# A change to a kernel

A Trainium2 kernel in raw Bass. Each change is traced through the code before it is run; then its result is given, and at the end why.

## The inputs

From the reference program:

~~~python
kernel_name = 'mk_xattn_seq_d1_seqx_r4_342eec'
_drawn_inputs = setup_inputs
def setup_inputs(seed: int=0):
    np.random.seed(seed)
    _w = jnp.asarray
    def _rec_inputs():
        import jax
        import jax.numpy as jnp
        _rk = jax.random.key(seed)
        x = 7.22e-05 + 1 * jax.random.normal(jax.random.fold_in(_rk, 1), (2, 512, 256), jnp.float32)
        _lenS = 512 - jax.random.randint(jax.random.fold_in(_rk, 7), (2,), 0, max(1, 512 // 4) + 1, jnp.int32)
        _lenS2 = 1024 - jax.random.randint(jax.random.fold_in(_rk, 8), (2,), 0, max(1, 1024 // 4) + 1, jnp.int32)
        _ctx_1024P = jax.random.normal(jax.random.fold_in(_rk, 11), (2, 16, 256), jnp.float32)
        _ctx_1024c = jax.random.dirichlet(jax.random.fold_in(_rk, 511), 0.3 * jnp.ones((16,), jnp.float32), (2, 1024))
        _ctx_1024t = jnp.einsum('bsk,bkd->bsd', _ctx_1024c, _ctx_1024P)
        _ctx_1024t = _ctx_1024t * jax.lax.rsqrt(jnp.mean(jnp.square(_ctx_1024t)) + 1e-12) * 0.953939
        ctx_1024 = 4.13588e-05 + 0.999923 * (_ctx_1024t + 0.3 * jax.random.normal(jax.random.fold_in(_rk, 611), (2, 1024, 256), jnp.float32))
        return (x, ctx_1024)
    x, ctx_1024 = _rec_inputs()
    def _L0_xattn_setup():
        import jax, jax.numpy as jnp
        import numpy as np
        N_HEAD, M_DIM, K_DIM, V_DIM = (16, 256, 64, 64)
        LN_EPS = 1e-05
        key = jax.random.key(seed)
        ks = jax.random.split(key, 10)
        B, L = (4, 512)
        q = jax.random.normal(ks[0], (B, L, M_DIM), dtype=jnp.float32)
        k = jax.random.normal(ks[1], (B, L, M_DIM), dtype=jnp.float32)
        v = jax.random.normal(ks[2], (B, L, M_DIM), dtype=jnp.float32)
        s = 1.0 / np.sqrt(M_DIM)
        W_qs = jax.random.normal(ks[3], (M_DIM, N_HEAD * K_DIM), dtype=jnp.float32) * s
        W_ks = jax.random.normal(ks[4], (M_DIM, N_HEAD * K_DIM), dtype=jnp.float32) * s
        W_vs = jax.random.normal(ks[5], (M_DIM, N_HEAD * V_DIM), dtype=jnp.float32) * s
        fc_w = jax.random.normal(ks[6], (N_HEAD * V_DIM, M_DIM), dtype=jnp.float32) * (1.0 / np.sqrt(N_HEAD * V_DIM))
        fc_b = jnp.zeros((M_DIM,), dtype=jnp.float32)
        ln_g = jnp.ones((M_DIM,), dtype=jnp.float32)
        ln_b = jnp.zeros((M_DIM,), dtype=jnp.float32)
        return {'q': q, 'k': k, 'v': v, 'W_qs': W_qs, 'W_ks': W_ks, 'W_vs': W_vs, 'fc_w': fc_w, 'fc_b': fc_b, 'ln_g': ln_g, 'ln_b': ln_b}
    _L0_xattn_all = _L0_xattn_setup()
    _L0_xattn_in = {k: v for k, v in _L0_xattn_all.items() if k in ('W_qs', 'W_ks', 'W_vs', 'fc_w', 'fc_b', 'ln_g', 'ln_b')}
    del _L0_xattn_all
    return {'x': x, 'ctx_1024': ctx_1024, 'L0_xattn_W_qs': _L0_xattn_in['W_qs'], 'L0_xattn_W_ks': _L0_xattn_in['W_ks'], 'L0_xattn_W_vs': _L0_xattn_in['W_vs'], 'L0_xattn_fc_w': _L0_xattn_in['fc_w'], 'L0_xattn_fc_b': _L0_xattn_in['fc_b'], 'L0_xattn_ln_g': _L0_xattn_in['ln_g'], 'L0_xattn_ln_b': _L0_xattn_in['ln_b']}
def setup_inputs(seed=0):
    import zlib
    import numpy as np
    out = dict(_drawn_inputs(seed))
    spreads = {'L0_xattn_fc_b': (0.0, 0.1), 'L0_xattn_ln_g': (1.0, 0.2), 'L0_xattn_ln_b': (0.0, 0.1)}
    factors = {}
    for name, (base, spread) in spreads.items():
        noise = np.random.default_rng([zlib.crc32(name.encode()), seed]).standard_normal(out[name].shape)
        drawn = base * np.exp(spread * noise) if base else spread * noise
        out[name] = jnp.asarray(drawn.astype(out[name].dtype))
    for name, factor in factors.items():
        out[name] = (out[name] * factor).astype(out[name].dtype)
    return out
~~~

## The kernel

This version passes the check below.

~~~python
import concourse.bass as bass
from concourse import mybir
from contextlib import ExitStack
F32 = mybir.dt.float32
F32R = mybir.dt.float32r
ALU = mybir.AluOpType
ACT = mybir.ActivationFunctionType
AX = mybir.AxisListType
P = 128
B, LQ, LK, D = 2, 512, 1024, 256
HEADS, DH = 16, 64
CC = D // P
PAIRS = HEADS // 2
PHASES = B * PAIRS
QT = LQ // P
KT = LK // P
RUNS = KT // 2
SWEEPS = 2 * QT
FIRST = SWEEPS
EXTRA = 3
GROUPS = PHASES // 2
SCALE = float(DH) ** -0.5
EPS = 1e-5
PRODUCTS = ((0, 0), (0, 1), (1, 0))
TURNS = CC + 2 * CC
PAIR, SINGLE, HEADS = (0, 1), (2,), (3,)
LAST = PHASES - 1
def prepares(n):
    return n + 2 if n + 2 < PHASES else None
def values_of(n):
    return n // 2 + 1 if n // 2 + 1 < GROUPS else None
def turns_second(n):
    return 1 <= n <= TURNS // 2
def sweeps_of(run):
    sweeps = [FIRST + 3 * run + i for i in range(3)] if run < EXTRA else [2 * run + FIRST + EXTRA + i for i in range(2)]
    return [s for s in sweeps if s < SWEEPS * PHASES]
def uses_in_order():
    order = [(("turn", 0, g), (g % 3,)) for g in range(QT)]
    order += [(("q", 0), (1,)), (("turn", 0, 4), (2,)), (("turn", 0, 5), (0,))]
    order += [(("k", 0, 0), HEADS), (("k", 0, 1), (2,))]
    order += [(("v", 0, j), (j % 2,)) for j in range(QT)]
    order += [(("q", 1), (2,)), (("max", 0), (0,)), (("k", 1, 0), (1,))]
    for n in range(PHASES):
        runs = [sweeps_of(RUNS * n + r) for r in range(RUNS)]
        pairs = [[(("sweep", s), PAIR) for s in sweeps] for sweeps in runs]
        order += pairs[0][:2]
        if n == 0:
            order += [(("k", 1, 1), SINGLE)]
        if prepares(n):
            order += [(("q", n + 2), (0,) if n == 0 else SINGLE), (("k", n + 2, 0), (1,) if n == 0 else (0,))]
        if turns_second(n):
            order += [(("turn", 1, 2 * (n - 1)), (1,))]
        if prepares(n):
            order += [(("k", n + 2, 1), SINGLE)]
        order += pairs[0][2:] + pairs[1][:2]
        if n:
            order += [(("den", n - 1), SINGLE)]
        order += pairs[1][2:] + pairs[2][:2]
        if values_of(n):
            order += [(("v", values_of(n), 2 * (n % 2)), SINGLE)]
        if turns_second(n):
            order += [(("turn", 1, 2 * (n - 1) + 1), (0,))]
        if values_of(n):
            order += [(("v", values_of(n), 2 * (n % 2) + 1), (1,))]
        if n >= 2:
            order += [(("out", n - 2, 0), (0,)), (("out", n - 2, 1), SINGLE)]
        order += pairs[2][2:] + pairs[3]
    order += [(("out", LAST - 1, 0), (0,)), (("out", LAST - 1, 1), (1,)), (("den", LAST), SINGLE)]
    return order + [(("out", LAST, t), (t % 2,)) for t in range(QT)]
ORDER = uses_in_order()
PLACE = dict(ORDER)
USE = {key: i for i, key in enumerate(key for key, _ in ORDER if key[0] != "sweep")}
def uses_before():
    holder, before = {}, {}
    for key, banks in ORDER:
        before[key] = sorted({holder[i] for i in banks if i in holder})
        holder.update((i, key) for i in banks)
    return before
BEFORE = uses_before()
def build(nc, x, ctx_in, W_qs, W_ks, W_vs, fc_w, fc_b, ln_g, ln_b, out):
    stack = ExitStack()
    with stack:
        def sb(name, shape, dt=F32):
            return stack.enter_context(nc.sbuf_tensor(name, shape, dt))
        def pb(name, width=512):
            return stack.enter_context(nc.psum_tensor(name, [P, width], F32))
        def sem(name):
            return stack.enter_context(nc.semaphore(name))
        xT = [sb(f"xT_{part}", [P, CC, B * LQ], F32R) for part in ("hi", "lo")]
        cT = [sb(f"cT_{part}", [P, CC, B * LK], F32R) for part in ("hi", "lo")]
        ctx_raw = sb("ctx_raw", [P, B * KT, D])
        wqk_raw = sb("wqk_raw", [P, 2, CC, P])
        wqk = [[sb(f"wqk{s}_{part}", [P, 2, CC, P], F32R) for part in ("hi", "lo")] for s in range(2)]
        wv_raw = sb("wv_raw", [P, CC, 2 * P])
        wv = [sb(f"wv_{part}", [P, CC, 2 * P], F32R) for part in ("hi", "lo")]
        wo_raw = sb("wo_raw", [P, D])
        wo = [sb(f"wo_{part}", [P, D], F32R) for part in ("hi", "lo")]
        fcb_row, g_row, b_row = (sb(s, [P, D]) for s in ("fcb_row", "g_row", "b_row"))
        q = [[sb(f"q{s}_{part}", [P, LQ], F32R) for part in ("hi", "lo")] for s in range(3)]
        k = [[sb(f"k{s}_{part}", [P, LK], F32R) for part in ("hi", "lo")] for s in range(3)]
        v = [sb(f"v{s}", [P, KT, 2 * P]) for s in range(2)]
        probs = [sb(f"probs{s}", [P, 2, LQ]) for s in range(4)]
        ksum = [sb(f"ksum{s}", [P, 2, LQ]) for s in range(2)]
        piece = [sb(f"piece{s}", [P, 2, 2, QT]) for s in range(2)]
        negmax = sb("negmax", [P, 2 * QT], F32R)
        negmax_wide = sb("negmax_wide", [P, P])
        negrow = sb("negrow", [P, QT, P], F32R)
        mask = sb("mask", [P, QT, P])
        seed = [sb(f"seed{s}", [P, 2, LQ]) for s in range(2)]
        o_raw = sb("o_raw", [P, LQ])
        den = sb("den", [P, LQ])
        o_norm = sb("o_norm", [P, LQ])
        o_part = [sb(f"o_{part}", [P, LQ], F32R) for part in ("hi", "lo")]
        y = sb("y", [P, B * QT, D])
        ident = sb("ident", [P, P])
        ones = sb("ones", [P, DH])
        eps = sb("eps", [P, 1])
        power = sb("power", [P, 1])
        ones_r = sb("ones_r", [P, P], F32R)
        stats = sb("stats", [P, B * QT, 6])
        meanvar = sb("meanvar", [P, B * QT, 2])
        rstd = sb("rstd", [P, B * QT])
        st = [pb(f"st{i}", 1024) for i in range(2)]
        heads = pb("heads")
        pair = pb("pair", 1024)
        single = pb("single")
        def st_bank(i, head):
            return st[i][:, head * 512:(head + 1) * 512]
        def bank(key):
            at = PLACE[key]
            if at == HEADS:
                return heads
            return single if at == SINGLE else pair[:, at[0] * 512:(at[-1] + 1) * 512]
        def sweep_banks(s):
            return st[s % 2] if s < FIRST else pair
        x_in = [sem(f"x_in{b}") for b in range(B)]
        ctx_loaded = [sem(f"ctx_loaded{i}") for i in range(2 * B)]
        fcb_in, wqk_in, wv_in, wo_in, gb_in, stored = (
            sem(s) for s in ("fcb_in", "wqk_in", "wv_in", "wo_in", "gb_in", "stored"))
        consts_zero, consts = sem("consts_zero"), sem("consts")
        ones_set = sem("ones_set")
        neg_zero, wide_done = sem("neg_zero"), sem("wide_done")
        y_init = sem("y_init")
        wqk_hi, wqk_split = sem("wqk_hi"), sem("wqk_split")
        wv_hi, wv_split = sem("wv_hi"), sem("wv_split")
        wo_hi, wo_split = sem("wo_hi"), sem("wo_split")
        aux_done = sem("aux_done")
        turned_hi, turned_lo = sem("turned_hi"), sem("turned_lo")
        qk_hi, qk_lo = sem("qk_hi"), sem("qk_lo")
        v_kept = sem("v_kept")
        sweep_done, piece_done = sem("sweep_done"), sem("piece_done")
        neg_done, negrow_done = sem("neg_done"), sem("negrow_done")
        max_stored, seed_in, seeded = sem("max_stored"), sem("seed_in"), sem("seeded")
        st_done, exp_done = sem("st_done"), sem("exp_done")
        ksum_done, ksum_last = sem("ksum_done"), sem("ksum_last")
        heads_done, heads_kept, den_kept = sem("heads_done"), sem("heads_kept"), sem("den_kept")
        recip_done, norm_done = sem("recip_done"), sem("norm_done")
        o_hi, o_lo = sem("o_hi"), sem("o_lo")
        y_done = sem("y_done")
        stats_done, var_done = sem("stats_done"), sem("var_done")
        var_eps, rstd_done = sem("var_eps"), sem("rstd_done")
        centred, ln_done = sem("centred"), sem("ln_done")
        ADDS = KT - 1
        def summed(c):
            n, kt = divmod(c, KT)
            return (ksum_last, max(kt, 1)) if n == LAST else (ksum_done, ADDS * n + max(kt, 1))
        def emptied(key):
            kind, n = key[0], key[1]
            return {
                "turn": lambda: (turned_lo, TURNS * n + key[2] + 1),
                "q": lambda: (qk_lo, 3 * n + 1),
                "k": lambda: (qk_lo, 3 * n + 2 + key[2]),
                "v": lambda: (v_kept, QT * n + key[2] + 1),
                "den": lambda: (den_kept, n + 1),
                "out": lambda: (y_done, 2 * n + key[2] + 1),
                "max": lambda: (negrow_done, n + 1),
                "sweep": lambda: (piece_done, n + 1),
            }[kind]()
        maxima = [nc.dram_tensor(f"maxima{i}", (2 * QT * P,), F32, kind="Internal").ap() for i in range(2)]
        block = stack.enter_context(nc.Block())
        @block.sync
        def _(eng):
            def load_wqk(n):
                at = n % PAIRS * P
                for i, src in enumerate((W_qs, W_ks)):
                    eng.dma_start(wqk_raw[:, i, :, :], src.rearrange("(c p) n -> p c n", p=P)
                                  [:, :, at:at + P]).then_inc(wqk_in, 16)
            def load_wv(g):
                at = g % (GROUPS // B) * 2 * P
                eng.dma_start(wv_raw[:, :, :], W_vs.rearrange("(c p) n -> p c n", p=P)
                              [:, :, at:at + 2 * P]).then_inc(wv_in, 16)
            def load_wo(n):
                at = n % PAIRS * P
                eng.dma_start(wo_raw[:, :], fc_w[at:at + P, :]).then_inc(wo_in, 16)
            def load_x(b):
                eng.dma_start(y[:, b * QT:(b + 1) * QT, :],
                              x[b].rearrange("(p t) d -> p t d", t=QT)).then_inc(x_in[b], 16)
            def load_ctx(b, half):
                t = half * KT // 2
                eng.dma_start(ctx_raw[:, b * KT + t:b * KT + t + KT // 2, :],
                              ctx_in[b].rearrange("(p t) d -> p t d", t=KT)[:, t:t + KT // 2, :]) \
                    .then_inc(ctx_loaded[2 * b + half], 16)
            def row(tile, src):
                return eng.dma_start(tile[:, :], src.rearrange("(a n) -> a n", a=1).broadcast_to([P, D]))
            def spread_max(n):
                eng.wait_ge(neg_done, n + 1)
                eng.dma_start(maxima[n % 2].rearrange("(h t p) -> p h t", h=2, t=QT),
                              negmax[:, :].bitcast(F32), allow_slow_non_contiguous=True).then_inc(max_stored, 16)
                eng.wait_ge(max_stored, 16 * (n + 1))
                eng.dma_start(seed[n % 2][:, :, :].rearrange("p h q -> p (h q)"),
                              maxima[n % 2].rearrange("(a n) -> a n", a=1).broadcast_to([P, 2 * LQ])) \
                    .then_inc(seed_in, 16)
            load_wqk(0)
            load_ctx(0, 1)
            load_wv(0)
            row(fcb_row, fc_b).then_inc(fcb_in, 16)
            load_wo(0)
            for n in range(1, 3):
                eng.wait_ge(wqk_split, n)
                load_wqk(n)
            load_x(1)
            load_ctx(1, 0)
            load_ctx(1, 1)
            row(g_row, ln_g).then_inc(gb_in, 16)
            row(b_row, ln_b).then_inc(gb_in, 16)
            spread_max(0)
            for n in range(PHASES):
                if n % 2 == 0 and n // 2 + 1 < GROUPS:
                    eng.wait_ge(wv_split, n // 2 + 1)
                    load_wv(n // 2 + 1)
                if n + 3 < PHASES:
                    eng.wait_ge(wqk_split, n + 3)
                    load_wqk(n + 3)
                if n >= 2:
                    eng.wait_ge(wo_split, n - 1)
                    load_wo(n - 1)
                if n + 1 < PHASES:
                    spread_max(n + 1)
            eng.wait_ge(wo_split, LAST)
            load_wo(LAST)
            out_tiles = [out[b].rearrange("(p t) d -> p t d", t=QT) for b in range(B)]
            eng.wait_ge(ln_done, QT)
            eng.dma_start(out_tiles[0], y[:, 0:QT, :]).then_inc(stored, 16)
            for t in range(QT):
                eng.wait_ge(ln_done, QT + t + 1)
                eng.dma_start(out_tiles[1][:, t, :], y[:, QT + t, :]).then_inc(stored, 16)
            eng.wait_ge(stored, 16 * (1 + QT))
        @block.gpsimd
        def _(eng):
            eng.memset(ident[:, :], 0.0).then_inc(consts_zero, 1)
            eng.wait_ge(consts_zero, 1)
            eng.affine_select(out=ident[:, :], in_=ident[:, :], compare_op=ALU.not_equal, fill=1.0, base=0,
                              pattern=[[-1, P]], channel_multiplier=1).then_inc(consts, 1)
            eng.memset(eps[:, :], EPS)
            eng.memset(power[:, :], -0.5)
            def split_wqk(n):
                eng.wait_ge(wqk_in, 32 * (n + 1))
                hi, lo = wqk[n % 2]
                eng.tensor_copy(hi[:, :, :, :], wqk_raw[:, :, :, :]).then_inc(wqk_hi, 1)
                eng.wait_ge(wqk_hi, n + 1)
                eng.tensor_tensor(lo[:, :, :, :], wqk_raw[:, :, :, :], hi[:, :, :, :].bitcast(F32),
                                  ALU.subtract).then_inc(wqk_split, 1)
            def split_wv(g):
                eng.wait_ge(wv_in, 16 * (g + 1))
                eng.tensor_copy(wv[0][:, :, :], wv_raw[:, :, :]).then_inc(wv_hi, 1)
                eng.wait_ge(wv_hi, g + 1)
                eng.tensor_tensor(wv[1][:, :, :], wv_raw[:, :, :], wv[0][:, :, :].bitcast(F32),
                                  ALU.subtract).then_inc(wv_split, 1)
            def split_wo(n):
                eng.wait_ge(wo_in, 16 * (n + 1))
                eng.tensor_copy(wo[0][:, :], wo_raw[:, :]).then_inc(wo_hi, 1)
                eng.wait_ge(wo_hi, n + 1)
                eng.tensor_tensor(wo[1][:, :], wo_raw[:, :], wo[0][:, :].bitcast(F32),
                                  ALU.subtract).then_inc(wo_split, 1)
            def start_y(b):
                eng.wait_ge(aux_done, USE["turn", b, CC - 1] + 1)
                tiles = y[:, b * QT:(b + 1) * QT, :]
                bias = fcb_row[:, :].rearrange("p (o d) -> p o d", o=1).broadcast_to([P, QT, D])
                eng.tensor_tensor(tiles, tiles, bias, ALU.add).then_inc(y_init, 1)
            def add_chunk(n, kt):
                c = KT * n + kt
                eng.wait_ge(exp_done, c + 1)
                if kt == 1 and n >= 2:
                    eng.wait_ge(aux_done, USE["den", n - 2] + 1)
                if kt > 1:
                    eng.wait_ge(ksum_done, ADDS * n + kt - 1)
                left = probs[(c - 1) % 4] if kt == 1 else ksum[n % 2]
                eng.tensor_tensor(ksum[n % 2][:, :, :], left[:, :, :], probs[c % 4][:, :, :],
                                  ALU.add).then_inc(ksum_done, 1)
            def normalise(n):
                eng.wait_ge(heads_kept, n + 1)
                eng.wait_ge(recip_done, QT * (n + 1))
                eng.tensor_tensor(o_norm[:, :], o_raw[:, :], den[:, :], ALU.mult).then_inc(norm_done, 1)
            def heads_lo(n):
                eng.wait_ge(o_hi, n + 1)
                eng.tensor_tensor(o_part[1][:, :], o_norm[:, :], o_part[0][:, :].bitcast(F32),
                                  ALU.subtract).then_inc(o_lo, 1)
            def deviation(t):
                eng.wait_ge(var_done, t + 1)
                eng.tensor_tensor(rstd[:, t:t + 1], meanvar[:, t, 1:2], eps[:, :], ALU.add).then_inc(var_eps, 1)
                eng.wait_ge(var_eps, t + 1)
                eng.tensor_tensor(rstd[:, t:t + 1], rstd[:, t:t + 1], power[:, :], ALU.pow).then_inc(rstd_done, 1)
            def normalise_last(t):
                tokens = slice(t * P, (t + 1) * P)
                eng.wait_ge(heads_kept, PHASES)
                eng.wait_ge(recip_done, QT * LAST + t + 1)
                eng.tensor_tensor(o_norm[:, tokens], o_raw[:, tokens], den[:, tokens],
                                  ALU.mult).then_inc(norm_done, 1)
            def heads_lo_last(t):
                tokens = slice(t * P, (t + 1) * P)
                eng.wait_ge(o_hi, LAST + t + 1)
                eng.tensor_tensor(o_part[1][:, tokens], o_norm[:, tokens], o_part[0][:, tokens].bitcast(F32),
                                  ALU.subtract).then_inc(o_lo, 1)
            split_wqk(0)
            eng.wait_ge(consts, 1)
            eng.tensor_tensor(mask[:, :, :],
                              ident[:, 0:QT].rearrange("p (q o) -> p q o", o=1).broadcast_to([P, QT, P]),
                              ident[:, DH:DH + QT].rearrange("p (q o) -> p q o", o=1).broadcast_to([P, QT, P]),
                              ALU.add).then_inc(consts, 1)
            split_wv(0)
            split_wqk(1)
            eng.wait_ge(fcb_in, 16)
            start_y(0)
            eng.wait_ge(aux_done, USE["k", 0, 1] + 1)
            split_wqk(2)
            for n in range(PHASES):
                if n >= 2:
                    normalise(n - 2)
                if n % 2 == 0 and n // 2 + 1 < GROUPS:
                    eng.wait_ge(aux_done, USE["v", n // 2, QT - 1] + 1)
                    split_wv(n // 2 + 1)
                if n < LAST:
                    add_chunk(n, 1)
                if n + 3 < PHASES:
                    eng.wait_ge(aux_done, USE["k", n + 1, 1] + 1)
                    split_wqk(n + 3)
                if n < LAST:
                    add_chunk(n, 2)
                    add_chunk(n, 3)
                if n >= 2:
                    heads_lo(n - 2)
                    if n >= 3:
                        eng.wait_ge(aux_done, USE["out", n - 3, 1] + 1)
                    split_wo(n - 2)
                if n == 2:
                    start_y(1)
                if n < LAST:
                    for kt in range(4, KT):
                        add_chunk(n, kt)
                if PAIRS + 2 <= n < PAIRS + 2 + QT:
                    deviation(n - PAIRS - 2)
            normalise(LAST - 1)
            heads_lo(LAST - 1)
            eng.wait_ge(aux_done, USE["out", LAST - 2, 1] + 1)
            split_wo(LAST - 1)
            eng.wait_ge(aux_done, USE["out", LAST - 1, 1] + 1)
            split_wo(LAST)
            for t in range(QT):
                normalise_last(t)
                if t:
                    heads_lo_last(t - 1)
            heads_lo_last(QT - 1)
            for t in range(QT, B * QT):
                deviation(t)
        @block.tensor
        def _(eng):
            def take(key):
                for other in BEFORE[key]:
                    eng.wait_ge(*emptied(other))
                return bank(key)
            def turn(b, g):
                to = take(("turn", b, g))
                if g < CC:
                    src, tile0, c = y, b * QT, g
                    eng.wait_ge(x_in[b], 16)
                else:
                    half, c = divmod(g - CC, CC)
                    src, tile0 = ctx_raw, b * KT + half * KT // 2
                    eng.wait_ge(ctx_loaded[2 * b + half], 16)
                for i in range(4):
                    last = nc.tensor.transpose(to[:, i * P:(i + 1) * P], src[:, tile0 + i, c * P:(c + 1) * P],
                                               ident[:, :])
                last.then_inc(aux_done, 1)
            def project(key, which, acts, at):
                to = take(key)
                n = key[1]
                for i, (a, b) in enumerate(PRODUCTS):
                    for c in range(CC):
                        last = nc.tensor.matmul(to[:, :], wqk[n % 2][a][:, which, c, :], acts[b][:, c, at:at + 512],
                                                start=(i == 0 and c == 0),
                                                stop=(i == len(PRODUCTS) - 1 and c == CC - 1))
                last.then_inc(aux_done, 1)
            def project_q(n):
                eng.wait_ge(wqk_split, n + 1)
                eng.wait_ge(turned_lo, TURNS * (n // PAIRS) + CC)
                project(("q", n), 0, xT, n // PAIRS * LQ)
            def project_k(n, half):
                eng.wait_ge(turned_lo, TURNS * (n // PAIRS) + CC + CC * (half + 1))
                project(("k", n, half), 1, cT, n // PAIRS * LK + half * 512)
            def project_v(g, j):
                to = take(("v", g, j))
                b = g // (GROUPS // B)
                if j == 0:
                    eng.wait_ge(turned_lo, TURNS * (b + 1))
                    eng.wait_ge(wv_split, g + 1)
                for t in range(2):
                    at = b * LK + (2 * j + t) * P
                    for i, (wp, ap) in enumerate(PRODUCTS):
                        for c in range(CC):
                            last = nc.tensor.matmul(to[:, t * 2 * P:(t + 1) * 2 * P], cT[ap][:, c, at:at + P],
                                                    wv[wp][:, c, :], start=(i == 0 and c == 0),
                                                    stop=(i == len(PRODUCTS) - 1 and c == CC - 1))
                last.then_inc(aux_done, 1)
            def sweep(s):
                n, i = divmod(s, SWEEPS)
                if n >= PHASES:
                    return
                half, qt = divmod(i, QT)
                if qt == 0:
                    eng.wait_ge(qk_hi, 3 * n + 2 + half)
                if s >= FIRST:
                    take(("sweep", s))
                elif s >= 2:
                    eng.wait_ge(piece_done, s - 1)
                qh, kh = q[n % 3][0], k[n % 3][0]
                to = sweep_banks(s)
                for head in range(2):
                    rows = slice(head * DH, (head + 1) * DH)
                    last = nc.tensor.matmul(to[:, head * 512:(head + 1) * 512], qh[rows, qt * P:(qt + 1) * P],
                                            kh[rows, half * 512:(half + 1) * 512], start=True, stop=True)
                last.then_inc(sweep_done, 1)
            def max_rows(n):
                to = take(("max", n))
                eng.wait_ge(wide_done, n + 1)
                nc.tensor.transpose(to[:, 0:P], negmax_wide[:, :], ident[:, :]).then_inc(aux_done, 1)
            def begin_scores(c):
                eng.wait_ge(piece_done, FIRST)
                eng.wait_ge(ones_set, 2)
                eng.wait_ge(negrow_done, 1)
                for head in range(2):
                    rows = slice(head * DH, (head + 1) * DH)
                    nc.tensor.matmul(st_bank(c, head), ones_r[rows, :],
                                     negrow[rows, :, :].rearrange("p t c -> p (t c)"),
                                     start=True, stop=False, skip_group_check=True)
            def scores(c):
                n, kt = divmod(c, KT)
                if kt == 0:
                    eng.wait_ge(qk_lo, 3 * n + 3)
                if c < 2:
                    begin_scores(c)
                else:
                    eng.wait_ge(seeded, c - 1)
                (qh, ql), (kh, kl) = q[n % 3], k[n % 3]
                keys = slice(kt * P, (kt + 1) * P)
                for left, right in ((kh, qh), (kl, qh), (kh, ql)):
                    for head in range(2):
                        rows = slice(head * DH, (head + 1) * DH)
                        last = nc.tensor.matmul(st_bank(c % 2, head), left[rows, keys], right[rows, :],
                                                start=False, stop=left is kh and right is ql, skip_group_check=True)
                last.then_inc(st_done, 1)
            def times_v(c):
                n, kt = divmod(c, KT)
                if kt == 0:
                    eng.wait_ge(v_kept, QT * (n // 2 + 1))
                    if n:
                        eng.wait_ge(heads_kept, n)
                eng.wait_ge(exp_done, c + 1)
                for head in range(2):
                    at = n % 2 * P + head * DH
                    last = nc.tensor.matmul(heads[head * DH:(head + 1) * DH, :], v[n // 2 % 2][:, kt, at:at + DH],
                                            probs[c % 4][:, head, :], start=(kt == 0), stop=(kt == KT - 1))
                if kt == KT - 1:
                    last.then_inc(heads_done, 1)
            def denominators(n):
                to = take(("den", n))
                eng.wait_ge(*summed(KT * n + KT - 1))
                for head in range(2):
                    last = nc.tensor.matmul(to[head * DH:(head + 1) * DH, :], ones[:, :], ksum[n % 2][:, head, :],
                                            start=True, stop=True)
                last.then_inc(aux_done, 1)
            def project_out_last(t):
                to = take(("out", LAST, t))
                if t == 0:
                    eng.wait_ge(wo_split, PHASES)
                eng.wait_ge(o_lo, LAST + t + 1)
                for i, (a, b) in enumerate(PRODUCTS):
                    last = nc.tensor.matmul(to[:, 0:D], o_part[a][:, t * P:(t + 1) * P], wo[b][:, :],
                                            start=(i == 0), stop=(i == len(PRODUCTS) - 1))
                last.then_inc(aux_done, 1)
            def project_out(n, half):
                to = take(("out", n, half))
                if half == 0:
                    eng.wait_ge(o_lo, n + 1)
                    eng.wait_ge(wo_split, n + 1)
                for t in range(2):
                    tokens = slice((2 * half + t) * P, (2 * half + t + 1) * P)
                    for i, (a, b) in enumerate(PRODUCTS):
                        last = nc.tensor.matmul(to[:, t * D:(t + 1) * D], o_part[a][:, tokens], wo[b][:, :],
                                                start=(i == 0), stop=(i == len(PRODUCTS) - 1))
                last.then_inc(aux_done, 1)
            eng.wait_ge(consts, 1)
            for g in range(QT):
                turn(0, g)
            project_q(0)
            turn(0, 4)
            turn(0, 5)
            project_k(0, 0)
            project_k(0, 1)
            for j in range(QT):
                sweep(2 * j)
                sweep(2 * j + 1)
                project_v(0, j)
            project_q(1)
            max_rows(0)
            project_k(1, 0)
            def run(n, r):
                c = KT * n + 2 * r
                sweeps = sweeps_of(RUNS * n + r)
                for s in sweeps[:1]:
                    sweep(s)
                scores(c)
                scores(c + 1)
                for s in sweeps[1:2]:
                    sweep(s)
            for n in range(PHASES):
                run(n, 0)
                if n == 0:
                    project_k(1, 1)
                if prepares(n):
                    project_q(n + 2)
                    project_k(n + 2, 0)
                if turns_second(n):
                    turn(1, 2 * (n - 1))
                if prepares(n):
                    project_k(n + 2, 1)
                for s in sweeps_of(RUNS * n)[2:]:
                    sweep(s)
                run(n, 1)
                for kt in range(4):
                    times_v(KT * n + kt)
                if n:
                    denominators(n - 1)
                for s in sweeps_of(RUNS * n + 1)[2:]:
                    sweep(s)
                run(n, 2)
                if values_of(n):
                    project_v(values_of(n), 2 * (n % 2))
                if turns_second(n):
                    turn(1, 2 * (n - 1) + 1)
                if values_of(n):
                    project_v(values_of(n), 2 * (n % 2) + 1)
                if n >= 2:
                    project_out(n - 2, 0)
                    project_out(n - 2, 1)
                for s in sweeps_of(RUNS * n + 2)[2:]:
                    sweep(s)
                run(n, 3)
                for kt in range(4, KT):
                    times_v(KT * n + kt)
            project_out(LAST - 1, 0)
            project_out(LAST - 1, 1)
            denominators(LAST)
            for t in range(QT):
                project_out_last(t)
        @block.scalar
        def _(eng):
            def turn_hi(b, g):
                key = ("turn", b, g)
                eng.wait_ge(aux_done, USE[key] + 1)
                if g < CC:
                    to = xT[0][:, g, b * LQ:(b + 1) * LQ]
                else:
                    half, c = divmod(g - CC, CC)
                    to = cT[0][:, c, b * LK + half * 512:b * LK + (half + 1) * 512]
                nc.scalar.activation(to, bank(key)[:, :], ACT.Copy).then_inc(turned_hi, 1)
            def q_hi(n):
                eng.wait_ge(aux_done, USE["q", n] + 1)
                nc.scalar.activation(q[n % 3][0][:, :], bank(("q", n))[:, :], ACT.Copy, scale=SCALE).then_inc(qk_hi, 1)
            def k_hi(n, half):
                key = ("k", n, half)
                eng.wait_ge(aux_done, USE[key] + 1)
                nc.scalar.activation(k[n % 3][0][:, half * 512:(half + 1) * 512], bank(key)[:, :], ACT.Copy) \
                    .then_inc(qk_hi, 1)
            def keep_v(g, j):
                key = ("v", g, j)
                eng.wait_ge(aux_done, USE[key] + 1)
                nc.scalar.activation(v[g % 2][:, 2 * j:2 * j + 2, :],
                                     bank(key)[:, :].rearrange("p (t n) -> p t n", t=2), ACT.Copy).then_inc(v_kept, 1)
            def keep_heads(n):
                eng.wait_ge(heads_done, n + 1)
                if n:
                    eng.wait_ge(norm_done, n)
                nc.scalar.activation(o_raw[:, :], heads[:, :], ACT.Copy).then_inc(heads_kept, 1)
            def keep_denominators(n):
                eng.wait_ge(aux_done, USE["den", n] + 1)
                if n:
                    eng.wait_ge(norm_done, n)
                nc.scalar.activation(den[:, :], bank(("den", n))[:, :], ACT.Copy).then_inc(den_kept, 1)
            def heads_hi(n):
                eng.wait_ge(norm_done, n + 1)
                nc.scalar.activation(o_part[0][:, :], o_norm[:, :], ACT.Copy).then_inc(o_hi, 1)
            def heads_hi_last(t):
                tokens = slice(t * P, (t + 1) * P)
                eng.wait_ge(norm_done, LAST + t + 1)
                nc.scalar.activation(o_part[0][:, tokens], o_norm[:, tokens], ACT.Copy).then_inc(o_hi, 1)
            def exps(c):
                if c >= 4:
                    eng.wait_ge(*summed(c - 4))
                eng.wait_ge(st_done, c + 1)
                nc.scalar.activation(probs[c % 4][:, :, :], st[c % 2][:, :].rearrange("p (h q) -> p h q", h=2),
                                     ACT.Exp).then_inc(exp_done, 1)
            def seed_scores(c):
                n, kt = divmod(c, KT)
                if n >= PHASES:
                    return
                if kt == 0 or c == 2:
                    eng.wait_ge(seed_in, 16 * (n + 1))
                eng.wait_ge(exp_done, c - 1)
                nc.scalar.activation(st[c % 2][:, :].rearrange("p (h q) -> p h q", h=2), seed[n % 2][:, :, :],
                                     ACT.Copy).then_inc(seeded, 1)
            eng.dma_start(y[:, 0:QT, :], x[0].rearrange("(p t) d -> p t d", t=QT)).then_inc(x_in[0], 16)
            eng.dma_start(ctx_raw[:, 0:QT, :], ctx_in[0].rearrange("(p t) d -> p t d", t=KT)[:, 0:QT, :]) \
                .then_inc(ctx_loaded[0], 16)
            for g in range(QT):
                turn_hi(0, g)
            q_hi(0)
            turn_hi(0, 4)
            turn_hi(0, 5)
            k_hi(0, 0)
            k_hi(0, 1)
            for j in range(QT):
                keep_v(0, j)
            q_hi(1)
            k_hi(1, 0)
            for n in range(PHASES):
                c = KT * n
                exps(c)
                exps(c + 1)
                if n:
                    keep_heads(n - 1)
                if n == 0:
                    k_hi(1, 1)
                if prepares(n):
                    q_hi(n + 2)
                seed_scores(c + 2)
                if prepares(n):
                    k_hi(n + 2, 0)
                if turns_second(n):
                    turn_hi(1, 2 * (n - 1))
                seed_scores(c + 3)
                if prepares(n):
                    k_hi(n + 2, 1)
                exps(c + 2)
                exps(c + 3)
                seed_scores(c + 4)
                seed_scores(c + 5)
                if n >= 2:
                    heads_hi(n - 2)
                if n:
                    keep_denominators(n - 1)
                exps(c + 4)
                exps(c + 5)
                if values_of(n):
                    keep_v(values_of(n), 2 * (n % 2))
                seed_scores(c + 6)
                if turns_second(n):
                    turn_hi(1, 2 * (n - 1) + 1)
                if values_of(n):
                    keep_v(values_of(n), 2 * (n % 2) + 1)
                seed_scores(c + 7)
                exps(c + 6)
                exps(c + 7)
                seed_scores(c + 8)
                seed_scores(c + 9)
            keep_heads(LAST)
            heads_hi(LAST - 1)
            for t in range(QT):
                heads_hi_last(t)
        @block.vector
        def _(eng):
            nc.vector.memset(ones[:, :], 1.0).then_inc(ones_set, 1)
            nc.vector.memset(negmax_wide[:, :], 0.0).then_inc(neg_zero, 1)
            nc.vector.memset(ones_r[:, :].bitcast(F32), 1.0).then_inc(ones_set, 1)
            def turn_lo(b, g):
                key = ("turn", b, g)
                if g < CC:
                    hi, lo = (part[:, g, b * LQ:(b + 1) * LQ] for part in xT)
                else:
                    half, c = divmod(g - CC, CC)
                    hi, lo = (part[:, c, b * LK + half * 512:b * LK + (half + 1) * 512] for part in cT)
                eng.wait_ge(turned_hi, TURNS * b + g + 1)
                nc.vector.tensor_tensor(lo, bank(key)[:, :], hi.bitcast(F32), ALU.subtract).then_inc(turned_lo, 1)
            def q_lo(n):
                eng.wait_ge(qk_hi, 3 * n + 1)
                hi, lo = q[n % 3]
                nc.vector.scalar_tensor_tensor(lo[:, :], bank(("q", n))[:, :], SCALE, hi[:, :].bitcast(F32),
                                               ALU.mult, ALU.subtract).then_inc(qk_lo, 1)
            def k_lo(n, half):
                eng.wait_ge(qk_hi, 3 * n + 2 + half)
                hi, lo = (part[:, half * 512:(half + 1) * 512] for part in k[n % 3])
                nc.vector.tensor_tensor(lo, bank(("k", n, half))[:, :], hi.bitcast(F32), ALU.subtract) \
                    .then_inc(qk_lo, 1)
            def pieces(s):
                n, i = divmod(s, SWEEPS)
                if n >= PHASES:
                    return
                half, qt = divmod(i, QT)
                eng.wait_ge(sweep_done, s + 1)
                nc.vector.tensor_reduce(piece[n % 2][:, half, :, qt], sweep_banks(s)[:, :].rearrange("p (h k) -> p h k", h=2),
                                        AX.X, ALU.max, negate=True).then_inc(piece_done, 1)
            def join_max(n):
                eng.wait_ge(piece_done, SWEEPS * (n + 1))
                if n:
                    eng.wait_ge(max_stored, 16 * n)
                nc.vector.tensor_reduce(negmax[:, :].rearrange("p (h c) -> p h c", h=2),
                                        piece[n % 2][:, :, :, :].rearrange("p f h t -> p h t f"),
                                        AX.X, ALU.min).then_inc(neg_done, 1)
            def widen_max():
                eng.wait_ge(neg_done, 1)
                eng.wait_ge(neg_zero, 1)
                nc.vector.tensor_copy(negmax_wide[:, :].rearrange("p (h c) -> p h c", h=2)[:, :, 0:QT],
                                      negmax[:, :].bitcast(F32).rearrange("p (h c) -> p h c", h=2)) \
                    .then_inc(wide_done, 1)
            def mask_max(n):
                eng.wait_ge(aux_done, USE["max", n] + 1)
                eng.wait_ge(consts, 2)
                rows = bank(("max", n))[:, 0:P].rearrange("p (o c) -> p o c", o=1).broadcast_to([P, QT, P])
                nc.vector.tensor_tensor(negrow[:, :, :], rows, mask[:, :, :], ALU.mult).then_inc(negrow_done, 1)
            def reciprocals(n, t):
                part = den[:, t * P:(t + 1) * P]
                eng.wait_ge(den_kept, n + 1)
                nc.vector.reciprocal(part, part).then_inc(recip_done, 1)
            def reciprocals_last(t):
                tokens = slice(t * P, (t + 1) * P)
                eng.wait_ge(aux_done, USE["den", LAST] + 1)
                if t == 0:
                    eng.wait_ge(norm_done, LAST)
                nc.vector.reciprocal(den[:, tokens], bank(("den", LAST))[:, tokens]).then_inc(recip_done, 1)
            def add_chunk(n, kt):
                c = KT * n + kt
                eng.wait_ge(exp_done, c + 1)
                if kt == 1:
                    eng.wait_ge(aux_done, USE["den", n - 2] + 1)
                if kt > 1:
                    eng.wait_ge(ksum_last, kt - 1)
                left = probs[(c - 1) % 4] if kt == 1 else ksum[n % 2]
                nc.vector.tensor_tensor(ksum[n % 2][:, :, :], left[:, :, :], probs[c % 4][:, :, :],
                                        ALU.add).then_inc(ksum_last, 1)
            def add_y(n, half):
                key = ("out", n, half)
                b = n // PAIRS
                eng.wait_ge(aux_done, USE[key] + 1)
                if n % PAIRS == 0:
                    eng.wait_ge(y_init, b + 1)
                else:
                    eng.wait_ge(y_done, 2 * (n - 1) + half + 1)
                tiles = y[:, b * QT + 2 * half:b * QT + 2 * half + 2, :]
                nc.vector.tensor_tensor(tiles, bank(key)[:, :].rearrange("p (t d) -> p t d", d=D), tiles,
                                        ALU.add).then_inc(y_done, 1)
            def add_y_last(t):
                key = ("out", LAST, t)
                eng.wait_ge(aux_done, USE[key] + 1)
                eng.wait_ge(y_done, 2 * (LAST - 1) + t // 2 + 1)
                tile = y[:, QT + t, :]
                nc.vector.tensor_tensor(tile, bank(key)[:, 0:D], tile, ALU.add).then_inc(y_done, 1)
            def row_statistics(t):
                nc.vector.bn_stats(stats[:, t, :], y[:, t, :]).then_inc(stats_done, 1)
            def row_moments(t):
                eng.wait_ge(stats_done, t + 1)
                nc.vector.bn_aggr(meanvar[:, t, :], stats[:, t, :]).then_inc(var_done, 1)
            def centre(t):
                if t == 0:
                    eng.wait_ge(gb_in, 32)
                eng.wait_ge(var_done, t + 1)
                nc.vector.scalar_tensor_tensor(y[:, t, :], y[:, t, :], meanvar[:, t, 0:1], g_row[:, :],
                                               ALU.subtract, ALU.mult).then_inc(centred, 1)
            def scale_rows(t):
                eng.wait_ge(rstd_done, t + 1)
                eng.wait_ge(centred, t + 1)
                nc.vector.scalar_tensor_tensor(y[:, t, :], y[:, t, :], rstd[:, t:t + 1], b_row[:, :],
                                               ALU.mult, ALU.add).then_inc(ln_done, 1)
            for g in range(TURNS):
                turn_lo(0, g)
            q_lo(0)
            k_lo(0, 0)
            pieces(0)
            pieces(1)
            k_lo(0, 1)
            for s in range(2, FIRST):
                pieces(s)
            join_max(0)
            widen_max()
            q_lo(1)
            mask_max(0)
            k_lo(1, 0)
            for n in range(PHASES):
                s = [sweeps_of(RUNS * n + r) for r in range(RUNS)]
                def adds(first, count):
                    if n == LAST:
                        for kt in range(first, first + count):
                            add_chunk(n, kt)
                for i in s[0][:2]:
                    pieces(i)
                adds(1, 1)
                if n == 0:
                    k_lo(1, 1)
                if prepares(n):
                    q_lo(n + 2)
                    k_lo(n + 2, 0)
                if turns_second(n):
                    turn_lo(1, 2 * (n - 1))
                for i in s[0][2:] + s[1][:2]:
                    pieces(i)
                adds(2, 2)
                if prepares(n):
                    k_lo(n + 2, 1)
                if PAIRS + 2 <= n < PAIRS + 2 + QT:
                    row_statistics(n - PAIRS - 2)
                    row_moments(n - PAIRS - 2)
                if PAIRS + 3 <= n < PAIRS + 3 + QT:
                    centre(n - PAIRS - 3)
                    scale_rows(n - PAIRS - 3)
                for i in s[1][2:] + s[2][:1]:
                    pieces(i)
                if n + 1 < PHASES and n:
                    join_max(n + 1)
                for i in s[2][1:2]:
                    pieces(i)
                if n == 0:
                    join_max(1)
                adds(4, 1)
                if n:
                    reciprocals(n - 1, 0)
                    reciprocals(n - 1, 1)
                adds(5, 1)
                if turns_second(n):
                    turn_lo(1, 2 * (n - 1) + 1)
                if n >= 2:
                    add_y(n - 2, 0)
                if n == LAST:
                    reciprocals(n - 1, 2)
                    reciprocals(n - 1, 3)
                for i in s[2][2:] + s[3]:
                    pieces(i)
                adds(6, 2)
                if n >= 2:
                    add_y(n - 2, 1)
                if 0 < n < LAST:
                    reciprocals(n - 1, 2)
                    reciprocals(n - 1, 3)
            add_y(LAST - 1, 0)
            add_y(LAST - 1, 1)
            reciprocals_last(0)
            reciprocals_last(1)
            reciprocals_last(2)
            reciprocals_last(3)
            for t in range(QT):
                add_y_last(t)
                eng.wait_ge(y_done, 2 * LAST + t + 1)
                row_statistics(QT + t)
                row_moments(QT + t)
                centre(QT + t)
                if t:
                    scale_rows(QT + t - 1)
            scale_rows(B * QT - 1)
_INS = ['x', 'ctx_1024', 'L0_xattn_W_qs', 'L0_xattn_W_ks', 'L0_xattn_W_vs', 'L0_xattn_fc_w', 'L0_xattn_fc_b',
        'L0_xattn_ln_g', 'L0_xattn_ln_b']
def kernel(**inputs):
    import numpy as _np
    import concourse.bacc as _bacc
    from concourse import mybir as _mybir
    from concourse.bass_utils import run_bass_kernel_spmd as _run
    nc = _bacc.Bacc("TRN2", target_bir_lowering=False, num_devices=1)
    arrays, args = {}, []
    for name in _INS:
        a = _np.ascontiguousarray(inputs[name])
        arrays[f"in_{name}"] = a
        args.append(nc.dram_tensor(f"in_{name}", a.shape, _mybir.dt.from_np(a.dtype), kind="ExternalInput").ap())
    args.append(nc.dram_tensor("out_0", (B, LQ, D), _mybir.dt.float32, kind="ExternalOutput").ap())
    build(nc, *args)
    r = _run(nc, [arrays], core_ids=[0])
    return r.results[0]["out_0"]
~~~

## The check

Each version is built for the chip and then run in the instruction-level simulator with its race detector on. The run must end, and the outputs must be finite and agree with the reference within bounds. A version can fail by a data race, a semaphore race, a deadlock, NaN or inf, wrong values, a read of memory that it has not written, or a refusal by the build. The simulator fills memory that was never written with NaN and refuses most reads of bytes that still belong to an earlier tile. The race detector takes semaphore waits and drains, with what follows from them, as order. Queue order serves between TensorE's matmuls and transposes, except in the row-tile case below; on another engine it does not order a compute instruction's write after an earlier compute instruction's read, whatever the distance. It also counts as data races, when nothing orders them, two engines on one PSUM bank and 32-partition quadrant, reads included; two matmuls from different row tiles of one tiling mode into one bank and quadrant; and two Pool instructions in which different Q7 cores both read or both write the same 16 partitions, the cores being counted from each operand's start partition. A wait on an engine's compute instruction covers its earlier compute instructions. Most reads of SBUF or PSUM bytes last written under another tensor's name are refused, padding included.

## Change 1, to the kernel above

~~~diff
--- before.py
+++ after.py
@@ -17,7 +17,8 @@
 RUNS = KT // 2
 SWEEPS = 2 * QT
 FIRST = SWEEPS
-EXTRA = 3
+EXTRA = 4
+BLOCK = 32
 GROUPS = PHASES // 2
 SCALE = float(DH) ** -0.5
 EPS = 1e-5
@@ -102,7 +103,8 @@
         probs = [sb(f"probs{s}", [P, 2, LQ]) for s in range(4)]
         ksum = [sb(f"ksum{s}", [P, 2, LQ]) for s in range(2)]
         piece = [sb(f"piece{s}", [P, 2, 2, QT]) for s in range(2)]
-        negmax = sb("negmax", [P, 2 * QT], F32R)
+        negmax = sb("negmax", [P, BLOCK], F32R)
+        negmax_turned = [sb(f"negmax_turned{s}", [P, BLOCK]) for s in range(2)]
         negmax_wide = sb("negmax_wide", [P, P])
         negrow = sb("negrow", [P, QT, P], F32R)
         mask = sb("mask", [P, QT, P])
@@ -149,6 +151,7 @@
         qk_hi, qk_lo = sem("qk_hi"), sem("qk_lo")
         v_kept = sem("v_kept")
         sweep_done, piece_done = sem("sweep_done"), sem("piece_done")
+        neg_turned = sem("neg_turned")
         neg_done, negrow_done = sem("neg_done"), sem("negrow_done")
         max_stored, seed_in, seeded = sem("max_stored"), sem("seed_in"), sem("seeded")
         st_done, exp_done = sem("st_done"), sem("exp_done")
@@ -176,7 +179,7 @@
                 "max": lambda: (negrow_done, n + 1),
                 "sweep": lambda: (piece_done, n + 1),
             }[kind]()
-        maxima = [nc.dram_tensor(f"maxima{i}", (2 * QT * P,), F32, kind="Internal").ap() for i in range(2)]
+        maxima = [nc.dram_tensor(f"maxima{i}", (BLOCK * P,), F32, kind="Internal").ap() for i in range(2)]
         block = stack.enter_context(nc.Block())
         @block.sync
         def _(eng):
@@ -203,12 +206,12 @@
             def row(tile, src):
                 return eng.dma_start(tile[:, :], src.rearrange("(a n) -> a n", a=1).broadcast_to([P, D]))
             def spread_max(n):
-                eng.wait_ge(neg_done, n + 1)
-                eng.dma_start(maxima[n % 2].rearrange("(h t p) -> p h t", h=2, t=QT),
-                              negmax[:, :].bitcast(F32), allow_slow_non_contiguous=True).then_inc(max_stored, 16)
+                eng.wait_ge(neg_turned, n + 1)
+                eng.dma_start(maxima[n % 2].rearrange("(j b q) -> b j q", j=BLOCK, b=P // BLOCK),
+                              negmax_turned[n % 2][:, :]).then_inc(max_stored, 16)
                 eng.wait_ge(max_stored, 16 * (n + 1))
                 eng.dma_start(seed[n % 2][:, :, :].rearrange("p h q -> p (h q)"),
-                              maxima[n % 2].rearrange("(a n) -> a n", a=1).broadcast_to([P, 2 * LQ])) \
+                              maxima[n % 2][0:2 * LQ].rearrange("(a n) -> a n", a=1).broadcast_to([P, 2 * LQ])) \
                     .then_inc(seed_in, 16)
             load_wqk(0)
             load_ctx(0, 1)
@@ -557,6 +560,8 @@
                 run(n, 3)
                 for kt in range(4, KT):
                     times_v(KT * n + kt)
+                for s in sweeps_of(RUNS * n + 3)[2:]:
+                    sweep(s)
             project_out(LAST - 1, 0)
             project_out(LAST - 1, 1)
             denominators(LAST)
@@ -680,6 +685,7 @@
         def _(eng):
             nc.vector.memset(ones[:, :], 1.0).then_inc(ones_set, 1)
             nc.vector.memset(negmax_wide[:, :], 0.0).then_inc(neg_zero, 1)
+            nc.vector.memset(negmax[:, :].bitcast(F32), 0.0).then_inc(neg_zero, 1)
             nc.vector.memset(ones_r[:, :].bitcast(F32), 1.0).then_inc(ones_set, 1)
             def turn_lo(b, g):
                 key = ("turn", b, g)
@@ -710,16 +716,21 @@
                                         AX.X, ALU.max, negate=True).then_inc(piece_done, 1)
             def join_max(n):
                 eng.wait_ge(piece_done, SWEEPS * (n + 1))
-                if n:
-                    eng.wait_ge(max_stored, 16 * n)
-                nc.vector.tensor_reduce(negmax[:, :].rearrange("p (h c) -> p h c", h=2),
+                if n == 0:
+                    eng.wait_ge(neg_zero, 2)
+                else:
+                    eng.wait_ge(neg_turned, n)
+                nc.vector.tensor_reduce(negmax[:, 0:2 * QT].rearrange("p (h c) -> p h c", h=2),
                                         piece[n % 2][:, :, :, :].rearrange("p f h t -> p h t f"),
                                         AX.X, ALU.min).then_inc(neg_done, 1)
+            def turn_max(n):
+                eng.wait_ge(neg_done, n + 1)
+                if n >= 2:
+                    eng.wait_ge(max_stored, 16 * (n - 1))
+                nc.vector.transpose(negmax_turned[n % 2][:, :], negmax[:, :].bitcast(F32)).then_inc(neg_turned, 1)
             def widen_max():
-                eng.wait_ge(neg_done, 1)
-                eng.wait_ge(neg_zero, 1)
                 nc.vector.tensor_copy(negmax_wide[:, :].rearrange("p (h c) -> p h c", h=2)[:, :, 0:QT],
-                                      negmax[:, :].bitcast(F32).rearrange("p (h c) -> p h c", h=2)) \
+                                      negmax[:, 0:2 * QT].bitcast(F32).rearrange("p (h c) -> p h c", h=2)) \
                     .then_inc(wide_done, 1)
             def mask_max(n):
                 eng.wait_ge(aux_done, USE["max", n] + 1)
@@ -789,6 +800,7 @@
             for s in range(2, FIRST):
                 pieces(s)
             join_max(0)
+            turn_max(0)
             widen_max()
             q_lo(1)
             mask_max(0)
@@ -820,14 +832,14 @@
                 if PAIRS + 3 <= n < PAIRS + 3 + QT:
                     centre(n - PAIRS - 3)
                     scale_rows(n - PAIRS - 3)
-                for i in s[1][2:] + s[2][:1]:
-                    pieces(i)
                 if n + 1 < PHASES and n:
                     join_max(n + 1)
-                for i in s[2][1:2]:
+                    turn_max(n + 1)
+                for i in s[1][2:] + s[2][:2]:
                     pieces(i)
                 if n == 0:
                     join_max(1)
+                    turn_max(1)
                 adds(4, 1)
                 if n:
                     reciprocals(n - 1, 0)
~~~

### Trace

**Step 1. The hunks in order.**
1. `EXTRA` goes 3 → 4 and `BLOCK = 32` appears; `sweeps_of`, `ORDER` and `BEFORE` follow from it.
2. `negmax` becomes [P, 32]; two `negmax_turned` tiles [P, 32] are added.
3. Semaphore `neg_turned` is added.
4. `maxima` grows to 4096 elements.
5. `spread_max` waits on `neg_turned`, stores the turned tile through a new pattern and loads `[0:2 * LQ]`.
6. PE gets `sweeps_of(RUNS * n + 3)[2:]` after the last `times_v`.
7. DVE memsets `negmax`, with a second increment of `neg_zero`.
8. `join_max` has new waits and writes columns 0:8; `turn_max` is new; `widen_max` loses its waits.
9. The prologue gets `turn_max(0)`; in the phase loop `join_max(n + 1)` moves ahead of `s[1][2:] + s[2][:1]`, followed by `turn_max`.

**Step 2. Is the sweep numbering complete?** Runs 0 to 3 give 8-10, 11-13, 14-16, 17-19. Run 4 gives 2·4+8+4 = 20, 21. There is no gap or repeat. For n ≥ 1, phase n holds 8n+12 through 8n+19. Phase 14 starts at 124, run 57 has 126 and 127, and later runs are filtered to nothing. All 128 sweeps occur once.

**Step 3. Does PE issue order match `ORDER`?** `ORDER` ends each phase with `pairs[2][2:] + pairs[3]`. PE issues sweep 16 before `run(0, 3)`, then 17 and 18 inside it, then 19 in the new loop. Only `times_v` lies between, and it uses `heads`, which no sweep uses. Sweep 20 then waits for `piece_done` ≥ 20. DVE runs `s[2][2:] + s[3]` = 16, 17, 18, 19, which delivers it. The bookkeeping agrees.

**Step 4. Are q and k ready for the earlier sweeps?** Sweep 19 is phase 2, half 0, qt 3, and half 0 waited `qk_hi` ≥ 8 at sweep 16. Phase 0 projects q(2), k(2,0) and k(2,1) before sweep 10. In phase n the furthest sweep, 8n+19, belongs to phase n+2 half 0, also prepared in that phase. No unprepared operand is read.

**Step 5. Can `join_max` wait for pieces issued after it?** It needs 8(n+2) for `join_max(n + 1)`.
- n = 0: pieces before it are 8-12, then 13, 14, 15, so the count is 16, as needed.
- n = 1: pieces 20, 21, 22, 23 precede it; the count is 24, as needed.
- n = 14: pieces 124-127; the count is 128.

PE issues 8n+15 in `run(n, 1)`, before anything that needs DVE's later work. In phase 0, v(1,1) needs sweep 15 emptied, and piece 15 does not depend on v. Phase n's sweep 8n+18 needs out(n-2,0) emptied, and `add_y(n - 2, 0)` stands before `s[3]`. No cycle appears here.

**Step 6. Does a piece overwrite one still being joined?** `pieces(8n+16)` writes `piece[n % 2]`, read by `join_max(n)`. `turn_max(n)` waited `neg_done` ≥ n+1, one phase earlier, so that read is over. The concurrent `join_max(n + 1)` reads the other parity.

**Step 7. Hazards on `negmax`.** `join_max(0)` waits `neg_zero` ≥ 2, covering both memsets. `turn_max(0)` waits `neg_done` ≥ 1 before reading. `widen_max` follows on the same queue, so both waits already cover its inputs, the zeroed `negmax_wide` included. `join_max(1)` waits `neg_turned` ≥ 1, which covers only `turn_max(0)`; `widen_max` was issued after it and also reads `negmax`. Is that WAR loose? `max_rows(0)` waits `wide_done` ≥ 1, and DVE's `mask_max(0)` waits for that transpose through `aux_done`. The read is finished before phase 0 begins. Later joins have only `turn_max(n-1)` as reader, and the wait n covers it.

**Step 8. Hazards on `negmax_turned`.** `turn_max(2)` reuses slot 0 and waits `max_stored` ≥ 16, meaning store 0. `turn_max(15)` waits 224, covering stores 0 to 13. The queue waits for each store before issuing another, so no later store can contribute to an earlier threshold. Could that wait hang? Store n-1 sits in sync iteration n-2; its wait `wqk_split` ≥ n+1 is met by GpSimd work from iteration n-3, and `wo_split` ≥ n-3 is older. It always gets through before phase n-1's end.

**Step 9. The transpose and the layout.** Input is [128, 32] fp32 in SBUF, and output has the same shape. The Trainium skill states that the Vector transpose works on independent 32×32 blocks; both dimensions are multiples of 32. Thus turned[32b+j, q] = negmax[32b+q, j]. The destination `"(j b q) -> b j q"` places it at 128j+32b+q, which is 128j+p. With j = 4h+t this is the earlier `(h t p)` layout. Shapes are [4, 32, 32] against [128, 32], each 4096 elements in the same walk. SBUF steps partitions only in dim 0, and the partition split is on the DRAM side. The last dimension is contiguous on both sides. Columns 8-31 come from the memset, so no NaN goes out. The load takes 1024 = 8·128 elements, exactly j = 0..7.

**Step 10. Do the earlier maxima disturb `seed`, `maxima` or `seed_in`?** Load n overwrites `seed[n % 2]`, last read by `seed_scores(8n-9)`. `turn_max(n)` follows sweep 8n+7, issued in `run(n-1, 1)` after scores 8n-5. Scores 8n-9 already waited `seeded`, so that read is finished. For load 1, sweep 15 follows scores(4), which waited `seeded` ≥ 3, itself after `seed_in` ≥ 16. For load 2, sweep 23 follows scores(11), and seed 8 waited `seed_in` ≥ 32. Two seed loads therefore never overlap, and the same chain orders store n after load n-2 on `maxima`.

**Step 11. Space.** Growth is 96 + 256 = 352 bytes. The tiles sum to about 199 thousand bytes against about 212,800, so it is well clear.

**Step 12. Weighing.** No fault remains. The riskiest new accesses are `join_max(1)` overwriting `negmax` after `widen_max`, closed by `eng.wait_ge(aux_done, USE["max", n] + 1)` in `mask_max`, and the reshaped store, closed by its element walk. Residual doubt lies in the builder's acceptance of the [4, 32, 32] against [128, 32] DMA and the fp32 block transpose. The forecast is that it passes.

Verdict before the run: it passes the check (chance of passing: 88 in 100).

### Result

The version passed the check.

## Why change 1 passed

A near version deadlocked:

~~~text
DeadlockException: Deadlock detected!
simulate(): machine quiescent with 20 timeline(s) still parked — deadlock:
  core 0 I-1229: parked on SemWait { wait: SyncWait { sync_type: semaphore, id: 131, ant_name: Some("piece_done"), wait_mode: sem_ge_imm, wait_value: Some(20), wait_reg: None }, receive_overhead_ns: 29 }
  core 0 I-289: parked on SemWait { wait: SyncWait { sync_type: semaphore, id: 139, ant_name: Some("exp_done"), wait_mode: sem_ge_imm, wait_value: Some(10), wait_reg: None }, receive_overhead_ns: 35 }
[cut]
~~~

From that version to this one:

~~~diff
--- before.py
+++ after.py
@@ -561,4 +561,6 @@
                 for kt in range(4, KT):
                     times_v(KT * n + kt)
+                for s in sweeps_of(RUNS * n + 3)[2:]:
+                    sweep(s)
             project_out(LAST - 1, 0)
             project_out(LAST - 1, 1)
~~~

With `EXTRA = 4`, runs 0 to 3 each own three sweeps, so `sweeps_of(3)` is 17, 18, 19. `run(n, 3)` issues only `sweeps[:1]` and `sweeps[1:2]`. The first three runs of a phase had a `[2:]` loop for the third sweep. Run 3 needs one as well: `for s in sweeps_of(RUNS * n + 3)[2:]:`. In the kernel before the change, `EXTRA = 3` gave run 3 only sweeps 17 and 18, so no such loop was needed there.

Without the loop PE issues sweeps 0 to 18, and `sweep_done` stops at 19. The vector engine's `pieces(19)` waits for 20, so `piece_done` stays at 19. `ORDER` still lists sweep 19 before sweep 20, so `take(("sweep", 20))` waits for `piece_done` ≥ 20. That is the printed wait of I-1229. The instruction's engine is not printed; PE is likely. Scores 8 are never issued and `exp_done` stays below 10. I-289 waiting for 10 is likely GpSimd's `add_chunk(1, 1)`, a consequence.

The deciding rule comes from the code: each sweep counted in `ORDER` and in `pieces` must be issued exactly once by PE. The same cycle of waits would hang a chip (not run).

The trace in hindsight. Step 3 decided it, by placing sweep 19 in "the new loop" and matching `piece_done` ≥ 20.
Step 5: "PE issues 8n+15 in `run(n, 1)`" fails at n = 0; sweep 15 goes out in `run(0, 2)`, after scores(5).
Step 8: "Store n-1 sits in sync iteration n-2; its wait" names the wrong store. `16 * (n - 1)` needs stores 0 to n-2, the last in sync iteration n-3 (for n = 2, before the loop). "`wo_split` ≥ n-3 is older" is also false: that count is reached in GpSimd iteration n-2, later than n-3. The conclusion stands.
The pass settles the step 12 doubts about the build accepting the store's shapes and the fp32 transpose; chip behaviour is not run.

To carry over. When a constant changes how many items a schedule function gives each run, check that every place consuming its slices issues all of them once, and compare the issued count with the waits derived from the order table.
